# A change to a kernel

A Trainium2 kernel in raw Bass. Each change is traced through the code before it is run; then its result is given, and at the end why.

## The inputs

From the reference program:

~~~python
kernel_name = 'mk_adaln_attn_ffn_d1_seqx_r8_5a3939'
~~~

The reference program's inputs, by name, type and shape:

~~~text
x: float32 [32, 32, 512]
itok_B_0_30: int32 [32]
itok_B_0_7: int32 [32]
L0_cond_weights: float32 [32, 32, 32]
L0_attn_wq: float32 [512, 512]
L0_attn_wk: float32 [512, 512]
L0_attn_wv: float32 [512, 512]
L0_attn_wo: float32 [512, 512]
L0_cond2_W: float32 [512, 512]
L0_cond2_Wr: float32 [8, 512]
L0_cond2_A: float32 [8, 16, 512]
L0_cond2_B: float32 [8, 512, 16]
L0_ffn_up: float32 [16, 32, 128]
L0_ffn_down: float32 [16, 128, 32]
L0_ffn_perm: int32 [512]
~~~

## The kernel

This version passes the check below. Parts that the changes do not touch are left out, as marked.

~~~python
from contextlib import ExitStack
import numpy as np
import concourse.bass as bass
from concourse import mybir
F32 = mybir.dt.float32
F32R = mybir.dt.float32r
I32 = mybir.dt.int32
U32 = mybir.dt.uint32
BF16 = mybir.dt.bfloat16
ALU = mybir.AluOpType
ACT = mybir.ActivationFunctionType
AX_X = mybir.AxisListType.X
P = 128
B, T, D = 32, 32, 512
NH, HD = 32, 16
E, R = 8, 16
FH, FD, FM = 16, 32, 128
LANG_BIAS, SCALING = 5.0, 2.0
KC = D // P
TILES = B * T // P
BT = P // T
GT = 2
G = TILES // GT
N = GT * P
HC = P // HD
HG = HC // 2
XS = 3
MASKED = -1.0e30
NEVER = -3.0e38
# ... lines 30 to 36 stand in the diff
def constants():
    p = np.arange(P)
    c = np.zeros((P, CW), np.float32)
    def put(name, v):
        c[:, _AT[name][0]:_AT[name][1]] = v
    put("ident", np.eye(P))
    pos = np.arange(T, dtype=np.float32)
    theta = (np.float32(1.0) / np.float32(10000.0) ** (np.arange(0, HD, 2, dtype=np.float32) / np.float32(HD)))
    angle = np.outer(pos, theta.astype(np.float32)).astype(np.float32)
    by_row = angle[:, (p % HD) % (HD // 2)].T
    put("cos", np.cos(by_row))
    put("sin", np.where((p % HD < HD // 2)[:, None], -np.sin(by_row), np.sin(by_row)))
# ... lines 49 to 60 stand in the diff
            return ctx.enter_context(nc.sbuf_tensor(name, shape, dt))
        def sem(name):
            return ctx.enter_context(nc.semaphore(name))
        WT = {n: sb(f"{n}T", [P, 2, KC, D], F32R) for n in ("wq", "wk", "wv", "wo", "w2")}
        aT = sb("aT", [P, 2, KC, P], F32R)
        rT = sb("rT", [P, 2, KC, E], F32R)
        bT = sb("bT", [P, 2, D], F32R)
        dn = sb("dn", [P, FH, FD])
        unperm = sb("unperm", [P, KC, D], F32R)
        cst = sb("cst", [P, CW])
        mask_b = sb("mask_b", [P, T], BF16)
        ident_b = sb("ident_b", [P, P], BF16)
        xs = sb("xs", [P, XS, GT, D])
        wg = sb("wg", [P, TILES, T])
# ... lines 75 to 78 left out
        rot = sb("rot", [P, 2, N])
        kbd = sb("kbd", [P, GT, KC, BT, HG * T])
        vz = sb("vz", [P, GT, NH // 2, 3 * HD])
        pr = sb("pr", [P, 5, NH // 2, T])
        pbd = sb("pbd", [P, 2, NH // 2, BT, T])
        x1 = sb("x1", [P, 2, KC, N], F32R)
        y2 = sb("y2", [P, 2, KC, N], F32R)
        x2 = sb("x2", [P, KC, N])
        act = sb("act", [P, 2, 4, 2, N])
        small = sb("small", [P, 348])
# ... lines 89 to 107 stand in the diff
        lg = act_flat[0:E, 0:N]
        gex = act_flat[:, N:2 * N].rearrange("p (t e r) -> p t e r", t=GT, e=E)
# ... lines 110 to 112 left out
        def cut(*shape):
            n = int(np.prod(shape))
            v = small[:, _s[0]:_s[0] + n]
            _s[0] += n
            return v if len(shape) == 1 else v.rearrange("p (a b) -> p a b", a=shape[0])
        mx, sm = cut(4, NH // 2), cut(4, NH // 2)
        langf = cut(TILES)
        bias = cut(TILES, E)
        unused = cut(G)
# ... lines 122 to 128 stand in the diff
        BANKS = {"A": 2, "S": 2, "F": 4}
        rings = {r: [ctx.enter_context(nc.psum_tensor(f"ps_{r}{i}", [P, 512], F32)) for i in range(n)]
                 for r, n in BANKS.items()}
        full = {r: [sem(f"{r}{i}_full") for i in range(n)] for r, n in BANKS.items()}
        free = {r: [sem(f"{r}{i}_free") for i in range(n)] for r, n in BANKS.items()}
# ... lines 134 to 138 left out
            return "S", 4 * min(g + 2, G) + 2 * g + h
        F_AT = {}
# ... lines 141 to 153 stand in the diff
                   (_g, "XT", 0), (_g, "WO", 1))
        f_ffn(G - 2)
        f_fill((G - 1, "WO", 0), (G - 2, "UN", 0), (G - 1, "XT", 0), (G - 2, "UN", 1), (G - 1, "WO", 1))
        f_ffn(G - 1)
        f_fill((G - 1, "UN", 0), (G - 1, "UN", 1))
# ... lines 159 to 162 left out
        def prep(name, k=0):
            return Fi(name, k)
        COND, Q, K_, V = 0, 2, 4, 6
        def bank(item):
            r, n = item
            return rings[r][n % BANKS[r]]
        def wait_free(eng, item):
            r, n = item
            if n >= BANKS[r]:
                eng.wait_ge(free[r][n % BANKS[r]], n // BANKS[r])
        def wait_full(eng, item):
            r, n = item
            eng.wait_ge(full[r][n % BANKS[r]], n // BANKS[r] + 1)
# ... lines 176 to 183 stand in the diff
                wait_full(eng, S_scores(tile // GT, 2 * (tile % GT) + 1))
            else:
                eng.wait_ge(scored, (KC - 1) * tile + c + 1)
        def wait_pv(eng, n):
            tile, c = n // 4, n % 4
            if c == 3:
                wait_full(eng, PVi(tile // GT, tile % GT))
            else:
                eng.wait_ge(pv_done, 3 * tile + c + 1)
        def s_full(item):
            return full[item[0]][item[1] % BANKS[item[0]]]
        def s_free(item):
# ... lines 196 to 212 stand in the diff
        maxed, exped = sem("maxed"), sem("exped")
        mask_ready = sem("mask_ready")
        summed, recip, normed, turned = sem("summed"), sem("recip"), sem("normed"), sem("turned")
        pbd_zero, pbd_a, pv_done = sem("pbd_zero"), sem("pbd_a"), sem("pv_done")
        o_hi = sem("o_hi")
        x1_hi = sem("x1_hi")
        gstep, gex_ready = sem("gstep"), sem("gex_ready")
        gap, gexp = sem("gap"), sem("gexp")
        hg_hi, hg_ready = sem("hg_hi"), sem("hg_ready")
        y_hi = sem("y_hi")
        x_d = x.rearrange("(g t b) c d -> g (b c) t d", g=G, t=GT)
        out_d = out.rearrange("(g t b) c d -> g (b c) t d", g=G, t=GT)
        w_d = {"wq": wq, "wk": wk, "wv": wv, "wo": wo}
        block = ctx.enter_context(nc.Block())
        @block.sync
# ... lines 228 to 258 stand in the diff
                for t in range(GT):
                    wait_read(sp, Fi(g, "UN", t))
                    if g == G - 1:
                        sp.dma_start(out_d[g, :, t, :], xs[:, g % XS, t, :]).then_inc(d_out[g], 16)
                if g < G - 1:
                    sp.dma_start(out_d[g], xs[:, g % XS, :, :]).then_inc(d_out[g], 16)
                if g + XS < G:
                    sp.wait_ge(d_out[g], 16)
                    load_x(g + XS)
            for g in range(G):
                sp.wait_ge(d_out[g], 16 * GT if g == G - 1 else 16)
        @block.gpsimd
# ... lines 271 to 293 stand in the diff
                pool.wait_ge(rot_sin, n + 1)
                wait_read(pool, A(g, (Q, K_)[i // 2] + i % 2))
                pool.tensor_tensor(dst, dst, rv, ALU.add).then_inc(roped, 1)
            def k_blocks(g, t, c):
                n = 8 * g + 4 * t + c
                pool.wait_ge(roped, 4 * g + (4 if c >= 2 else 3))
                if g:
                    wait_scored(pool, n - GT * KC)
                kv = kr[:, c, P * t:P * t + P].rearrange("p (b s) -> p b s", b=BT)
                pool.tensor_tensor(
                    kbd[:, t, c, :, :].rearrange("p b (h s) -> p b h s", h=HG),
                    kv.unsqueeze(2).to_broadcast([P, BT, HG, T]),
                    con("head").unsqueeze(1).unsqueeze(3).to_broadcast([P, BT, HG, T]),
                    ALU.mult).then_inc(kbd_p, 1)
            def norm(g, i):
                n = 4 * g + i
                pool.wait_ge(recip, n + 1)
# ... lines 311 to 325 stand in the diff
                if g + 1 < G:
                    rope(g + 1, 0)
                norm(g, 2)
                norm(g, 3)
                if g + 1 < G:
                    for i in range(1, 4):
                        rope(g + 1, i)
                    for t in range(GT):
# ... lines 334 to 336 left out
        def _(pe):
            def mm3(dst, hi_l, lo_l, hi_r, lo_r, start, stop, skip=False):
# ... lines 339 to 356 stand in the diff
                it = A(g, COND + t)
                wait_free(pe, it)
                for c in range(KC):
                    last = pe.matmul(bank(it)[:, P * c:P * c + P], xs[:, g % XS, t, P * c:P * c + P],
                                     wbd[:, t, :, :], start=True, stop=True)
                last.then_inc(s_full(it), 1)
            def qk(g, name, first, i):
                W = WT[name]
                if name == "wq" and i == 0:
                    for t in range(GT):
                        wait_read(pe, A(g, COND + t))
                it = A(g, first + i)
                wait_free(pe, it)
# ... lines 370 to 375 stand in the diff
                last.then_inc(s_full(it), 1)
            def v(g, t):
                it = A(g, V + t)
                wait_free(pe, it)
                W = WT["wv"]
# ... lines 381 to 383 left out
                last.then_inc(s_full(it), 1)
            def scores(g, t):
                its = [S_scores(g, 2 * t + r) for r in range(2)]
                if g == 0 and t == 0:
                    pe.wait_ge(mask_ready, 2)
# ... lines 389 to 392 left out
                pe.wait_ge(roped, 4 * g + 4)
                for c in range(KC):
                    n = 8 * g + 4 * t + c
                    pe.wait_ge((kbd_v, kbd_p)[c % 2], n // 2 + 1)
                    for b in range(BT):
                        at = P * t + T * b
                        for r in range(2):
                            rows = slice(P // 2 * r, P // 2 * r + P // 2)
# ... lines 401 to 403 left out
                            if c == KC - 1 and b == BT - 1:
                                last.then_inc(s_full(its[r]), 1)
                    if c < KC - 1:
                        last.then_inc(scored, 1)
            def pv(g, t, c):
# ... lines 409 to 420 left out
                last.then_inc(pv_done if c < KC - 1 else s_full(it), 1)
            def wo_proj(g, t):
# ... lines 423 to 429 left out
                last.then_inc(s_full(it), 1)
            def turn_x1(g, t):
                it = Fi(g, "XT", t)
                wait_free(pe, it)
                wait_read(pe, Fi(g, "WO", t))
                for c in range(KC):
                    last = pe.transpose(bank(it)[:, P * c:P * c + P], xs[:, g % XS, t, P * c:P * c + P], ident)
                last.then_inc(s_full(it), 1)
            def lora_down(g):
                it = Fi(g, "LR")
                wait_free(pe, it)
                for t in range(GT):
                    wait_read(pe, Fi(g, "XT", t))
# ... lines 443 to 445 left out
                last.then_inc(s_full(it), 1)
# ... lines 447 to 451 left out
                last.then_inc(s_full(it), 1)
            def turn_logits(g):
# ... lines 454 to 458 left out
                last.then_inc(s_full(it), 1)
            def turn_gates(g):
# ... lines 461 to 466 left out
                last.then_inc(s_full(it), 1)
# ... lines 468 to 475 left out
            def experts_lora(g, i):
# ... lines 477 to 482 left out
                last.then_inc(s_full(it), 1)
            def ffn_up(g, r):
                wait_read(pe, Fi(g, "W", r))
                for c in (2 * r, 2 * r + 1):
                    for j in range(4):
# ... lines 488 to 490 left out
                        at = slice(FD * j, FD * j + FD)
                        last = pe.matmul(bank(it)[:, N * (c % 2):N * (c % 2) + N], upw[at, c, :], x2[at, c, :],
                                         start=True, stop=True)
                        if c % 2:
                            last.then_inc(s_full(it), 1)
            def ffn_down(g, c):
# ... lines 497 to 505 left out
                if c % 2:
                    last.then_inc(s_full(it), 1)
            def unpermute(g, t, halves=(0, 1)):
                it = Fi(g, "UN", t)
                for i in halves:
# ... lines 511 to 513 left out
                    for c in (2 * i, 2 * i + 1):
                        for part in range(2):
                            last = pe.matmul(bank(it)[:, :], y2[:, part, c, P * t:P * t + P], unperm[:, c, :],
                                             start=(c == 0 and part == 0), stop=(c == KC - 1 and part == 1),
# ... lines 518 to 567 stand in the diff
            for g in range(G):
                more = g + 1 < G
# ... lines 570 to 591 left out
                if g == 0:
# ... lines 593 to 597 left out
                    qk(1, "wk", K_, 1)
                    v(1, 0)
                    pv(0, 1, 0)
                    pv(0, 1, 1)
# ... lines 602 to 607 stand in the diff
                    qk(g + 1, "wk", K_, 1)
                    ffn_up(g - 1, 1)
# ... lines 610 to 638 left out
                if not more:
                    pv(g, 1, 2)
                    pv(g, 1, 3)
# ... lines 642 to 650 stand in the diff
            experts_base(G - 1, 0)
            turn_logits(G - 1)
# ... lines 653 to 661 left out
            for half in range(2):
                for t in range(GT):
                    unpermute(G - 1, t, (half,))
        @block.scalar
# ... lines 666 to 676 stand in the diff
                copy(xc[:, 0, :, P * t:P * t + P], bank(it)[:, :].rearrange("p (c n) -> p c n", c=KC)
                     ).then_inc(xc_hi, 1)
            def v_out(g, t):
                it = A(g, V + t)
                if g == 0 and t == 0:
                    sc.wait_ge(vz_zero, 1)
                if g:
                    wait_full(sc, PVi(g - 1, t))
                wait_full(sc, it)
                dst = vz[:, t, :, :].rearrange("p q (s f) -> p q s f", f=HD)[:, :, 0:3:2, :]
                copy(dst, bank(it)[:, :].rearrange("p (q s f) -> p q s f", s=2, f=HD)).then_inc(s_free(it), 1)
            def exp(g, i):
                wait_read(sc, S_scores(g, i))
                sc.activation(pr[:, i, :, :], pr[:, i, :, :], ACT.Exp, scale=float(HD) ** -0.5
                              ).then_inc(exped, 1)
            def gate_exp(g):
                sc.wait_ge(gap, g + 1)
                sc.activation(e2, e2, ACT.Exp).then_inc(gexp, 1)
            def gelu_table(g):
                sc.activation(unused[:, g:g + 1], con("pos"), ACT.Gelu)
            def h_out(g):
                it = Fi(g, "LH")
                wait_full(sc, it)
                copy(hs, bank(it)[:, 0:N]).then_inc(s_free(it), 1)
            def probs_block(g, t, i):
                n = 4 * g + 2 * t + i
                sc.wait_ge(turned, n + 1)
                if n >= 2:
                    wait_pv(sc, 2 * (n - 2) + 1)
                else:
                    sc.wait_ge(pbd_zero, 2)
                for b in range(BT):
                    at = slice(T * b, T * b + T)
                    last = copy(pbd[at, i, :, b, :], pT(2 * t + i)[at, :, :])
                last.then_inc(pbd_a, 1)
            def split_hi(it, dst, s):
                wait_full(sc, it)
                copy(dst, bank(it)[:, :].rearrange("p (c n) -> p c n", n=dst.shape[-1])).then_inc(s, 1)
            def gelu(g, r):
                for j in range(4):
                    it = Fi(g, "UP", r, j)
                    wait_full(sc, it)
                    if g and j == 0:
                        wait_full(sc, S_down(g - 1, r))
                    sc.activation(act[:, r, j, :, :], bank(it)[:, :].rearrange("p (h n) -> p h n", h=2), ACT.Gelu
                                  ).then_inc(s_free(it), 1)
            def x2_out(g):
                for i in range(2):
                    it = Fi(g, "W", i)
                    wait_full(sc, it)
                    copy(x2[:, 2 * i:2 * i + 2, :], bank(it)[:, :].rearrange("p (c n) -> p c n", n=N)
                         ).then_inc(s_free(it), 1)
            def y_out(g, i):
                split_hi(S_down(g, i), y2[:, 0, 2 * i:2 * i + 2, :], y_hi)
            def o_out(g, t):
# ... lines 732 to 757 stand in the diff
            for g in range(G):
                more = g + 1 < G
# ... lines 760 to 792 left out
                if more:
                    v_out(g + 1, 1)
# ... lines 795 to 800 stand in the diff
            h_out(G - 1)
# ... lines 802 to 809 left out
        def _(ve):
            steps = [0]
            def step(ins):
                steps[0] += 1
                ins.then_inc(setup, 1)
                ve.wait_ge(setup, steps[0])
            def split_lo(it, hi, lo, s_hi, n_hi):
                ve.wait_ge(s_hi, n_hi)
                src = bank(it)[:, 0:hi.free_size()]
                if len(hi.shape) == 3:
# ... lines 820 to 830 stand in the diff
            def blocks(g):
                ve.wait_ge(d_wg[g], 16 * GT)
                if g:
                    wait_full(ve, A(g - 1, COND + 1))
                for b in range(BT):
                    i = ve.tensor_scalar(wbd[:, :, b, :], wg[:, GT * g:GT * g + GT, :],
                                         con("seq")[:, b:b + 1], None, ALU.mult)
                i.then_inc(wbd_ready, 1)
            def rope(g, i):
                n = 4 * g + i
                it = A(g, (Q, K_)[i // 2] + i % 2)
# ... lines 842 to 852 stand in the diff
            def k_blocks(g, t, c):
                n = 8 * g + 4 * t + c
                ve.wait_ge(roped, 4 * g + (4 if c >= 2 else 3))
                if g:
                    wait_scored(ve, n - GT * KC)
                kv = kr[:, c, P * t:P * t + P].rearrange("p (b s) -> p b s", b=BT)
                ve.tensor_tensor(
                    kbd[:, t, c, :, :].rearrange("p b (h s) -> p b h s", h=HG),
                    kv.unsqueeze(2).to_broadcast([P, BT, HG, T]),
                    con("head").unsqueeze(1).unsqueeze(3).to_broadcast([P, BT, HG, T]),
                    ALU.mult).then_inc(kbd_v, 1)
            def max_shift(g, i):
                it = S_scores(g, i)
# ... lines 866 to 873 stand in the diff
                                 ALU.subtract).then_inc(s_free(it), 1)
            def sums(g, i):
                n = 4 * g + i
                ve.wait_ge(exped, n + 1)
                ve.tensor_reduce(sm[:, i, :], pr[:, i, :, :], AX_X, ALU.add).then_inc(summed, 1)
                ve.wait_ge(summed, n + 1)
                ve.reciprocal(mx[:, i, :], sm[:, i, :]).then_inc(recip, 1)
            def turn(g, i):
# ... lines 882 to 884 left out
                ve.transpose(pT(i), pr[:, i, :, :]).then_inc(turned, 1)
            def o_lo(g, t):
                at = slice(P * t, P * t + P)
                o = attn
                split_lo(PVi(g, t), o[:, 0, :, at], o[:, 1, :, at], o_hi, GT * g + t + 1)
            def add_x(g, t):
                it = Fi(g, "WO", t)
                wait_full(ve, it)
                ve.tensor_tensor(xs[:, g % XS, t, :], bank(it)[:, :], xs[:, g % XS, t, :], ALU.add
                                 ).then_inc(s_free(it), 1)
            def x1_lo(g, t):
                at = slice(P * t, P * t + P)
                split_lo(Fi(g, "XT", t), x1[:, 0, :, at], x1[:, 1, :, at], x1_hi, GT * g + t + 1)
            def logits_out(g):
                it = Fi(g, "LR")
                wait_full(ve, it)
                ve.tensor_copy(lg, bank(it)[0:E, 0:N]).then_inc(s_free(it), 1)
# ... lines 902 to 906 left out
            def gates_top(g):
                it = Fi(g, "LT")
                wide = [P, GT, E]
                def w(v):
                    return v.unsqueeze(2).to_broadcast(wide)
                experts_, experts16 = (con(n).unsqueeze(1).to_broadcast(wide) for n in ("expert", "expert16"))
                wait_full(ve, it)
                ve.tensor_tensor(L, bank(it)[:, 0:GT * E].rearrange("p (t e) -> p t e", t=GT),
                                 bias[:, GT * g:GT * g + GT, :], ALU.add).then_inc(s_free(it), 1)
# ... lines 916 to 926 left out
                ve.tensor_tensor(e2, m2, m1, ALU.subtract).then_inc(gap, 1)
            def gates_out(g):
                def w(v):
                    return v.unsqueeze(2).to_broadcast([P, GT, E])
# ... lines 931 to 937 left out
                ve.tensor_scalar(gex, cand.unsqueeze(3).to_broadcast([P, GT, E, R]), SCALING, None,
                                 ALU.mult).then_inc(gex_ready, 1)
            def gate_h(g):
# ... lines 941 to 943 left out
                ve.tensor_tensor(hgf, bank(it)[:, 0:N], hs, ALU.mult).then_inc(s_free(it), 1)
# ... lines 945 to 947 left out
                ve.tensor_tensor(hg[:, 1, :], hgf, hg[:, 0, :].bitcast(F32), ALU.subtract).then_inc(hg_ready, 1)
            def y_lo(g, i):
                at = slice(2 * i, 2 * i + 2)
                split_lo(S_down(g, i), y2[:, 0, at, :], y2[:, 1, at, :], y_hi, 2 * g + i + 1)
            def add_ffn(g, t):
                it = Fi(g, "UN", t)
# ... lines 954 to 1001 stand in the diff
                    if more:
# ... lines 1003 to 1007 left out
                if g:
# ... lines 1009 to 1016 stand in the diff
                if g:
# ... lines 1018 to 1039 left out
                if more:
                    rope(g + 1, 3)
                    for t in range(GT):
                        k_blocks(g + 1, t, 0)
                        k_blocks(g + 1, t, 2)
                o_lo(g, 0)
                if g:
# ... lines 1047 to 1052 stand in the diff
                    add_x(g, 0)
                    x1_lo(g, 0)
# ... lines 1055 to 1065 left out
            gate_h(G - 1)
            y_lo(G - 1, 0)
# ... lines 1068 to 1076 stand in the diff
    nc = _bacc.Bacc("TRN2", target_bir_lowering=False, num_devices=1,
                     dynamic_dma_scratch_size=4096)
    arrays, args = {}, []
    def give(name, a):
# ... lines 1081 to 1092 stand in the diff
    return r.results[0]["out_0"]
~~~

## The check

Each version is built for the chip and then run in the instruction-level simulator with its race detector on. The run must end, and the outputs must be finite and agree with the reference within bounds. A version can fail by a data race, a semaphore race, a deadlock, NaN or inf, wrong values, a read of memory that it has not written, or a refusal by the build. The simulator fills memory that was never written with NaN and refuses most reads of bytes that still belong to an earlier tile.

## Change 1, to the kernel above

~~~diff
--- before.py
+++ after.py
@@ -30,7 +30,7 @@
 _AT = {}
 _W = 0
 for _name, _n in [("ident", P), ("cos", T), ("sin", T), ("causal", T), ("head", HG), ("seq", BT),
-                  ("row", KC), ("pos", 1), ("expert", E), ("expert16", E)]:
+                  ("pos", 1), ("expert", E), ("expert16", E)]:
     _AT[_name] = (_W, _W + _n)
     _W += _n
 CW = _W
@@ -49,12 +49,11 @@
     put("causal", np.where(np.arange(T)[None] <= (p % T)[:, None], 0.0, MASKED))
     put("head", (p // HD % HG)[:, None] == np.arange(HG)[None])
     put("seq", (p // T)[:, None] == np.arange(BT)[None])
-    put("row", p[:, None] + P * np.arange(KC)[None])
     put("pos", (p % T)[:, None])
     put("expert", np.arange(E)[None])
     put("expert16", np.arange(E)[None] + 16)
     return c
-def build(nc, x, subj, lang, wcond, wq, wk, wv, wo, w2, wr, wa, wb, up, down, perm, consts, out):
+def build(nc, x, who, wcond, wq, wk, wv, wo, w2, wr, wa, wb, up, down, perm, consts, cols, out):
     ctx = ExitStack()
     with ctx:
         def sb(name, shape, dt=F32):
@@ -89,19 +88,22 @@
         idx = sb("idx", [P, TILES], U32)
         permc = sb("permc", [P, KC], I32)
         upw = sb("upw", [P, KC, FM])
-        raw_q = pbd[:, 0, :, :, :].rearrange("p b c d -> p (b c d)").rearrange("p (c k) -> p c k", c=KC)
-        raw_k = act[:, 0, :, :, :].rearrange("p a b n -> p (a b n)").rearrange("p (c k) -> p c k", c=KC)
-        raw_v = pr[:, 0:4, :, :].rearrange("p a b n -> p (a b n)").rearrange("p (c k) -> p c k", c=KC)
-        raw_a = raw_q[:, 0, :]
-        raw_b = raw_q[:, 1, :].rearrange("p (c e r) -> p c e r", c=KC, e=E)
-        raw_r = raw_q[:, 2, :]
-        raw_p = raw_q[:, 3, :].bitcast(I32)
-        pick = y2[:, :, :, :].rearrange("p s c n -> p (s c n)").rearrange("p (c k) -> p c k", c=KC)
-        raw_o = xs[:, 1:3, :, :].rearrange("p a t d -> p (a t) d")
-        raw_w2 = raw_k
-        bs = x1[:, :, 0:2, :].rearrange("p s a n -> p s (a n)")
+        def rows_of(tile):
+            return tile.rearrange("p (c k) -> p c k", c=KC)
+        raw = {"wq": rows_of(pbd[:, 0, :, :, :].rearrange("p b c d -> p (b c d)")),
+               "wk": rows_of(act[:, 0, :, :, :].rearrange("p a b n -> p (a b n)")),
+               "wv": rows_of(act[:, 1, :, :, :].rearrange("p a b n -> p (a b n)")),
+               "wo": rows_of(pr[:, 0:4, :, :].rearrange("p a b n -> p (a b n)")),
+               "w2": xs[:, 1:3, :, :].rearrange("p a t d -> p (a t) d")}
+        raw_a = rows_of(x2[:, 0:2, :].rearrange("p a n -> p (a n)"))
+        raw_b = rows_of(x2[:, 2:4, :].rearrange("p a n -> p (a n)"))
+        rot_odd = x2[:, 2:4, :]
+        col_no = kbd[:, 0, 0, :, :].rearrange("p b k -> p (b k)")
+        raw_r = rows_of(kbd[:, 0, 2, 0, 0:KC * E])
         attn = x1
         hg = y2[:, :, 0, :]
+        def rot_of(g, i):
+            return rot_odd if g == 0 and i % 2 else rot[:, :, :]
         def pT(i):
             return pr[:, (i - 1) % 5, :, :]
         act_flat = act[:, 0, :, :, :].rearrange("p a b n -> p (a b n)")
@@ -122,7 +124,8 @@
         L, eq, cand, oh1, oh2 = (cut(GT, E) for _ in range(5))
         L2 = cut(GT, E)
         m1, m2, i1, e2, g1, g2 = (cut(GT) for _ in range(6))
-        ids = rot[:, 0, 0:2 * B].bitcast(I32).rearrange("p (a b) -> p a b", a=2)
+        permf = cut(KC)
+        ids = sb("ids", [P, 2, TILES], I32)
         def con(name):
             return cst[:, _AT[name][0]:_AT[name][1]]
         ident = con("ident")
@@ -141,13 +144,11 @@
         def f_fill(*names):
             for name in names:
                 F_AT[name] = len(F_AT)
-        PREP = {"wq": KC, "wk": KC, "wv": KC, "wo": KC, "unperm": KC, "w2": KC, "b": 2, "a": 1, "r": 1}
-        for _n, _k in PREP.items():
-            f_fill(*((_n, k) for k in range(_k)))
+        f_fill(*(("w2", k) for k in range(KC)))
         def f_ffn(g):
             f_fill((g, "XT", 1), (g, "LR"), (g, "LH"), (g, "W", 0), (g, "LT"), (g, "W", 1), (g, "GTR"))
             f_fill(*((g, "UP", r, j) for r in range(2) for j in range(4)))
-        f_fill((0, "PV", 0), (0, "PV", 1), (0, "WO", 0), (0, "XT", 0), (0, "WO", 1))
+        f_fill((0, "PV", 0), (0, "PV", 1), ("b", 0), (0, "WO", 0), (0, "XT", 0), (0, "WO", 1))
         for _g in range(1, G - 1):
             f_ffn(_g - 1)
             f_fill((_g, "PV", 0), (_g, "PV", 1), (_g - 1, "UN", 0), (_g - 1, "UN", 1), (_g, "WO", 0),
@@ -176,8 +177,9 @@
         def wait_read(eng, item):
             r, n = item
             eng.wait_ge(free[r][n % BANKS[r]], n // BANKS[r] + 1)
-        def wait_prep(eng, name, n=4):
-            wait_read(eng, prep(name, n - 1))
+        W_AT = {"wq": 0, "wk": 2, "wv": 4, "wo": 6, "a": 8, "r": 9}
+        def wait_w(eng, name, n=2):
+            eng.wait_ge(w_lo, W_AT[name] + n)
         def wait_scored(eng, n):
             tile, c = n // KC, n % KC
             if c == KC - 1:
@@ -196,17 +198,17 @@
             return free[item[0]][item[1] % BANKS[item[0]]]
         d_x = [sem(f"d_x{g}") for g in range(G)]
         d_cst, d_ids, d_permc = sem("d_cst"), sem("d_ids"), sem("d_permc")
-        d_w = {n: sem(f"d_{n}") for n in ("wq", "wk", "wv", "wo", "w2")}
-        d_wq2 = sem("d_wq2")
-        d_lora, d_up, d_dn, d_wg = sem("d_lora"), sem("d_up"), sem("d_dn"), [sem(f"d_wg{g}") for g in range(G)]
+        d_w = {n: sem(f"d_{n}") for n in ("wq", "wk", "wv", "wo", "w2", "a", "b", "r")}
+        d_wq2, d_cols = sem("d_wq2"), sem("d_cols")
+        d_up, d_dn, d_wg = sem("d_up"), sem("d_dn"), [sem(f"d_wg{g}") for g in range(G)]
+        w_hi, w_lo = sem("w_hi"), sem("w_lo")
         d_out = [sem(f"d_out{g}") for g in range(G)]
         idx_ready = sem("idx_ready")
         setup = sem("setup")
         wbd_ready = sem("wbd_ready")
         vz_zero = sem("vz_zero")
         prep_hi = sem("prep_hi")
-        pick_ready = sem("pick_ready")
-        bs_hi, bs_ready = sem("bs_hi"), sem("bs_ready")
+        unperm_ready = sem("unperm_ready")
         xc_hi = sem("xc_hi")
         rot_shuf, rot_sin, roped = sem("rot_shuf"), sem("rot_sin"), sem("roped")
         kbd_v, kbd_p, scored = sem("kbd_v"), sem("kbd_p"), sem("scored")
@@ -228,31 +230,23 @@
         def _(sp):
             def load_x(g):
                 sp.dma_start(xs[:, g % XS, :, :], x_d[g]).then_inc(d_x[g], 16)
-            def load_w(name, dst):
-                sp.dma_start(dst, w_d[name].rearrange("(c p) k -> p c k", p=P)).then_inc(d_w[name], 16)
+            def load_w(name):
+                sp.dma_start(raw[name], w_d[name].rearrange("(c p) k -> p c k", p=P)).then_inc(d_w[name], 16)
             sp.dma_start(cst[:, :], consts).then_inc(d_cst, 16)
             wq_rows = wq.rearrange("(c p) k -> p c k", p=P)
-            for h, landed in ((slice(0, D // 2), d_w["wq"]), (slice(D // 2, D), d_wq2)):
-                sp.dma_start(raw_q[:, :, h], wq_rows[:, :, h]).then_inc(landed, 16)
+            sp.dma_start(raw["wq"][:, 0:2, :], wq_rows[:, 0:2, :]).then_inc(d_w["wq"], 16)
             load_x(0)
-            with nc.allow_non_contiguous_dma(reason="512 indices, once"):
-                sp.dma_start(permc[:, :], perm.rearrange("(c p) -> p c", p=P)).then_inc(d_permc, 16)
-            sp.wait_ge(d_wg[0], 16 * GT)
-            load_w("wk", raw_k)
-            load_w("wv", raw_v)
-            load_w("wo", raw_o)
-            wait_prep(sp, "wq")
-            sp.dma_start(raw_a, wa.rearrange("e r d -> (e r) d")).then_inc(d_lora, 16)
-            for c in range(KC):
-                sp.dma_start(raw_b[:, c, :, :], wb[:, P * c:P * c + P, :].rearrange("e p r -> p e r")
-                             ).then_inc(d_lora, 16)
-            sp.dma_start(raw_r[0:E, :], wr).then_inc(d_lora, 16)
-            sp.dma_start(raw_p, perm.partition_broadcast(P)).then_inc(d_lora, 16)
-            for j in range(4):
-                sp.dma_start(upw[FD * j:FD * j + FD, :, :],
-                             up.rearrange("(c j) d m -> j d c m", j=4)[j]).then_inc(d_up, 16)
-            sp.dma_start(dn[:, :, :], down.rearrange("h m d -> m h d")).then_inc(d_dn, 16)
-            wait_prep(sp, "wo")
+            sp.dma_start(raw["wq"][:, 2:4, :], wq_rows[:, 2:4, :]).then_inc(d_wq2, 16)
+            load_w("wk")
+            load_w("wv")
+            load_w("wo")
+            sp.dma_start(col_no, cols).then_inc(d_cols, 16)
+            sp.dma_start(raw_a, wa.rearrange("(c p) k -> p c k", p=P)).then_inc(d_w["a"], 16)
+            with nc.allow_non_contiguous_dma(reason="the router's eight columns, once"):
+                sp.dma_start(raw_r, wr.rearrange("(c p) k -> p c k", p=P)).then_inc(d_w["r"], 16)
+            sp.dma_start(upw[:, :, :], up).then_inc(d_up, 16)
+            sp.dma_start(dn[:, :, :], down).then_inc(d_dn, 16)
+            wait_read(sp, prep("w2", KC - 1))
             load_x(1)
             load_x(2)
             for g in range(G):
@@ -271,23 +265,22 @@
         def _(pool):
             pool.memset(vz[:, :, :, :], 0.0).then_inc(vz_zero, 1)
             pool.memset(pbd[:, 1, :, :, :], 0.0).then_inc(pbd_zero, 1)
-            pool.wait_ge(idx_ready, 1)
-            for t in range(TILES):
-                pool.indirect_dma_start(out=wg[:, t, :], out_offset=None,
-                                        in_=wcond.rearrange("s c d -> (s c) d"),
-                                        in_offset=bass.IndirectOffsetOnAxis(ap=idx[:, t:t + 1], axis=0)
-                                        ).then_inc(d_wg[t // GT], 16)
-            pool.wait_ge(d_permc, 16)
-            wait_prep(pool, "wk")
-            for c in range(KC):
-                pool.indirect_dma_start(out=raw_w2[:, c, :], out_offset=None, in_=w2,
-                                        in_offset=bass.IndirectOffsetOnAxis(
-                                            ap=permc[:, c:c + 1].bitcast(U32), axis=0)
-                                        ).then_inc(d_w["w2"], 16)
+            def cond_rows(g):
+                for t in range(GT * g, GT * g + GT):
+                    pool.indirect_dma_start(out=wg[:, t, :], out_offset=None,
+                                            in_=wcond.rearrange("s c d -> (s c) d"),
+                                            in_offset=bass.IndirectOffsetOnAxis(ap=idx[:, t:t + 1], axis=0)
+                                            ).then_inc(d_wg[g], 16)
+            def perm_rows(dst, src, landed):
+                for c in range(KC):
+                    pool.indirect_dma_start(out=dst[:, c, :], out_offset=None, in_=src,
+                                            in_offset=bass.IndirectOffsetOnAxis(
+                                                ap=permc[:, c:c + 1].bitcast(U32), axis=0)
+                                            ).then_inc(landed, 16)
             def rope(g, i):
                 n = 4 * g + i
                 dst = (qr, kr)[i // 2][:, 2 * (i % 2):2 * (i % 2) + 2, :].rearrange("p c (b d) -> p (c b) d", d=T)
-                rv = rot[:, :, :].rearrange("p c (b d) -> p (c b) d", d=T)
+                rv = rot_of(g, i).rearrange("p c (b d) -> p (c b) d", d=T)
                 pool.wait_ge(rot_shuf, n + 1)
                 pool.tensor_tensor(rv, rv, con("sin").unsqueeze(1).to_broadcast([P, 2 * N // T, T]),
                                    ALU.mult).then_inc(rot_sin, 1)
@@ -311,15 +304,21 @@
                 pool.tensor_tensor(pr[:, i, :, :], pr[:, i, :, :],
                                    mx[:, i, :].unsqueeze(2).to_broadcast([P, NH // 2, T]),
                                    ALU.mult).then_inc(normed, 1)
+            pool.wait_ge(idx_ready, 1)
+            cond_rows(0)
+            pool.wait_ge(d_permc, 16)
+            perm_rows(raw["w2"], w2, d_w["w2"])
+            cond_rows(1)
             for i in range(4):
                 rope(0, i)
             for t in range(GT):
                 k_blocks(0, t, 1)
                 k_blocks(0, t, 3)
-            wait_full(pool, prep("r"))
-            pool.wait_ge(bs_ready, 1)
-            pool.wait_ge(pick_ready, KC)
+            wait_w(pool, "wq")
             pool.memset(pbd[:, 0, :, :, :], 0.0).then_inc(pbd_zero, 1)
+            perm_rows(raw_b, wb, d_w["b"])
+            cond_rows(2)
+            cond_rows(3)
             for g in range(G):
                 norm(g, 0)
                 norm(g, 1)
@@ -339,18 +338,21 @@
                 pe.matmul(dst, hi_l, hi_r, start=start, stop=False, skip_group_check=skip)
                 pe.matmul(dst, hi_l, lo_r, start=False, stop=False, skip_group_check=skip)
                 return pe.matmul(dst, lo_l, hi_r, start=False, stop=stop, skip_group_check=skip)
-            def prep_w(name, raw):
-                pe.wait_ge(d_w[name], 64 if name == "w2" else 16)
-                if name == "wq":
-                    pe.wait_ge(d_cst, 16)
+            def prep_w2():
+                pe.wait_ge(d_w["w2"], 16 * KC)
                 for k in range(KC):
-                    if name == "wq" and k == KC // 2:
-                        pe.wait_ge(d_wq2, 16)
-                    it = prep(name, k)
+                    it = prep("w2", k)
                     wait_free(pe, it)
                     for c in range(KC):
-                        last = pe.transpose(bank(it)[:, P * c:P * c + P], raw[:, c, P * k:P * k + P], ident)
+                        last = pe.transpose(bank(it)[:, P * c:P * c + P], raw["w2"][:, c, P * k:P * k + P], ident)
                     last.then_inc(s_full(it), 1)
+            def prep_b():
+                it = prep("b")
+                pe.wait_ge(d_w["b"], 16 * KC)
+                wait_free(pe, it)
+                for c in range(KC):
+                    last = pe.transpose(bank(it)[:, P * c:P * c + P], raw_b[:, c, :], ident)
+                last.then_inc(s_full(it), 1)
             def cond(g, t):
                 pe.wait_ge(d_x[g], 16)
                 pe.wait_ge(wbd_ready, g + 1)
@@ -370,6 +372,8 @@
                 for h in range(2):
                     c = 2 * i + h
                     for k in range(KC):
+                        if g == 0 and c == 0 and k % 2 == 0:
+                            wait_w(pe, name, k // 2 + 1)
                         last = mm3(bank(it)[:, N * h:N * h + N],
                                    W[:, 0, k, P * c:P * c + P], W[:, 1, k, P * c:P * c + P],
                                    xc[:, 0, k, :], xc[:, 1, k, :], k == 0, k == KC - 1)
@@ -518,50 +522,17 @@
                                              skip_group_check=True)
                     if i == 1:
                         last.then_inc(s_full(it), 1)
-            def prep_b():
-                pe.wait_ge(bs_ready, 1)
-                for part in range(2):
-                    it = prep("b", part)
-                    wait_free(pe, it)
-                    for c in range(KC):
-                        last = pe.matmul(bank(it)[:, :], bs[:, part, P * c:P * c + P],
-                                         pick[:, c, :], start=(c == 0), stop=(c == KC - 1))
-                    last.then_inc(s_full(it), 1)
-            def prep_ar():
-                for name, raw, n in (("a", raw_a, P), ("r", raw_r[0:E, :], E)):
-                    it = prep(name)
-                    wait_free(pe, it)
-                    for k in range(KC):
-                        last = pe.transpose(bank(it)[:, n * k:n * k + n], raw[:, P * k:P * k + P],
-                                            ident[0:n, 0:n])
-                    last.then_inc(s_full(it), 1)
-            prep_w("wq", raw_q)
+            pe.wait_ge(d_cst, 16)
             cond(0, 0)
             cond(0, 1)
-            prep_w("wk", raw_k)
-            wait_prep(pe, "wq")
             qk(0, "wq", Q, 0)
-            prep_w("wv", raw_v)
             qk(0, "wq", Q, 1)
-            wait_prep(pe, "wk")
             qk(0, "wk", K_, 0)
-            prep_w("wo", raw_o)
             qk(0, "wk", K_, 1)
-            for k in range(KC):
-                it = prep("unperm", k)
-                wait_free(pe, it)
-                for c in range(KC):
-                    if k == 0:
-                        pe.wait_ge(pick_ready, c + 1)
-                    last = pe.transpose(bank(it)[:, P * c:P * c + P], pick[:, c, P * k:P * k + P].bitcast(F32), ident)
-                last.then_inc(s_full(it), 1)
-            prep_w("w2", raw_w2)
-            prep_b()
-            wait_prep(pe, "wv")
+            prep_w2()
+            wait_w(pe, "wv")
             v(0, 0)
             scores(0, 0)
-            prep_ar()
-            wait_prep(pe, "wo")
             v(0, 1)
             cond(1, 0)
             cond(1, 1)
@@ -602,6 +573,8 @@
                     v(1, 1)
                     pv(0, 1, 2)
                     pv(0, 1, 3)
+                    prep_b()
+                    wait_w(pe, "wo")
                 elif more:
                     qk(g + 1, "wk", K_, 0)
                     ffn_up(g - 1, 0)
@@ -642,9 +615,11 @@
                     unpermute(g - 1, 1)
                 wo_proj(g, 1)
                 if g == 0:
-                    wait_prep(pe, "r", 1)
-                    pe.wait_ge(d_up, 64)
-                    wait_prep(pe, "unperm")
+                    wait_read(pe, prep("w2", KC - 1))
+                    wait_read(pe, prep("b"))
+                    wait_w(pe, "r", 1)
+                    pe.wait_ge(unperm_ready, KC)
+                    pe.wait_ge(d_up, 16)
                     pe.wait_ge(d_dn, 16)
             turn_x1(G - 1, 1)
             lora_down(G - 1)
@@ -666,11 +641,15 @@
         def _(sc):
             def copy(dst, src):
                 return sc.activation(dst, src, ACT.Copy)
-            def prep_his(name, n, dst):
-                for k in range(n):
-                    it = prep(name, k)
-                    wait_full(sc, it)
-                    copy(dst(k), bank(it)[:, 0:dst(k).free_size()]).then_inc(prep_hi, 1)
+            def w_his(name, src, dst, landed):
+                for h, got in enumerate(landed):
+                    if got is not None:
+                        sc.wait_ge(got, 16)
+                    rows = slice(KC // len(landed) * h, KC // len(landed) * h + KC // len(landed))
+                    copy(dst[:, 0, rows, :], src[:, rows, :]).then_inc(w_hi, 1)
+            def turned_hi(it, dst):
+                wait_full(sc, it)
+                copy(dst, bank(it)[:, :]).then_inc(prep_hi, 1)
             def cond_hi(g, t):
                 it = A(g, COND + t)
                 wait_full(sc, it)
@@ -732,26 +711,18 @@
                 split_hi(PVi(g, t), attn[:, 0, :, P * t:P * t + P], o_hi)
             def x1_out(g, t):
                 split_hi(Fi(g, "XT", t), x1[:, 0, :, P * t:P * t + P], x1_hi)
-            sc.dma_start(ids[:, 0, :], subj.partition_broadcast(P)).then_inc(d_ids, 16)
-            sc.dma_start(ids[:, 1, :], lang.partition_broadcast(P)).then_inc(d_ids, 16)
-            prep_his("wq", KC, lambda k: WT["wq"][:, 0, k, :])
+            sc.dma_start(ids[:, :, :], who).then_inc(d_ids, 16)
+            sc.dma_start(permc[:, :], perm).then_inc(d_permc, 16)
+            w_his("wq", raw["wq"], WT["wq"], (d_w["wq"], d_wq2))
             cond_hi(0, 0)
             cond_hi(0, 1)
-            prep_his("wk", KC, lambda k: WT["wk"][:, 0, k, :])
-            prep_his("wv", KC, lambda k: WT["wv"][:, 0, k, :])
-            prep_his("wo", KC, lambda k: WT["wo"][:, 0, k, :])
-            sc.wait_ge(d_lora, 16 * (3 + KC))
-            copy(bs[:, 0, :], raw_q[:, 1, :]).then_inc(bs_hi, 1)
+            for name in ("wk", "wv", "wo"):
+                w_his(name, raw[name], WT[name], (d_w[name], None))
+            w_his("a", raw_a, aT, (d_w["a"],))
+            w_his("r", raw_r, rT, (d_w["r"],))
             for k in range(KC):
-                it = prep("unperm", k)
-                wait_full(sc, it)
-                copy(unperm[:, k, :], bank(it)[:, :]).then_inc(s_free(it), 1)
-            prep_his("w2", KC, lambda k: WT["w2"][:, 0, k, :])
-            wait_full(sc, prep("b", 0))
-            copy(bT[:, 0, :], bank(prep("b", 0))[:, :]).then_inc(s_free(prep("b", 0)), 1)
+                turned_hi(prep("w2", k), WT["w2"][:, 0, k, :])
             v_out(0, 0)
-            prep_his("a", 1, lambda k: aT[:, 0, :, :].rearrange("p a b -> p (a b)"))
-            prep_his("r", 1, lambda k: rT[:, 0, :, :].rearrange("p a b -> p (a b)"))
             v_out(0, 1)
             cond_hi(1, 0)
             cond_hi(1, 1)
@@ -795,6 +766,8 @@
                 else:
                     x1_out(g, 0)
                 o_out(g, 1)
+                if g == 0:
+                    turned_hi(prep("b"), bT[:, 0, :])
                 if more:
                     x1_out(g, 0)
             x1_out(G - 1, 1)
@@ -820,11 +793,12 @@
                     src = src.rearrange("p (c n) -> p c n", n=hi.shape[-1])
                 wait_full(ve, it)
                 ve.tensor_tensor(lo, src, hi.bitcast(F32), ALU.subtract).then_inc(s_free(it), 1)
-            def prep_los(name, n, w):
-                his = F_AT[name, 0] - sum(n for w, n in (("unperm", KC), ("b", 2)) if F_AT[name, 0] > F_AT[w, 0])
-                for k in range(n):
-                    it = prep(name, k)
-                    split_lo(it, w(k, 0), w(k, 1), prep_hi, his + k + 1)
+            def w_los(name, src, dst, n):
+                for h in range(n):
+                    rows = slice(KC // n * h, KC // n * h + KC // n)
+                    ve.wait_ge(w_hi, W_AT[name] + h + 1)
+                    ve.tensor_tensor(dst[:, 1, rows, :], src[:, rows, :], dst[:, 0, rows, :].bitcast(F32),
+                                     ALU.subtract).then_inc(w_lo, 1)
             def cond_lo(g, t):
                 at = slice(P * t, P * t + P)
                 split_lo(A(g, COND + t), xc[:, 0, :, at], xc[:, 1, :, at], xc_hi, GT * g + t + 1)
@@ -842,11 +816,13 @@
                 dst = (qr, kr)[i // 2][:, 2 * (i % 2):2 * (i % 2) + 2, :].rearrange("p c (b d) -> p (c b) d", d=T)
                 src = bank(it)[:, :]
                 wait_full(ve, it)
-                if n:
+                if g == 0 and n > 1:
+                    ve.wait_ge(roped, n - 1)
+                elif g:
                     ve.wait_ge(roped, n)
                 half = HD // 2
                 order = [(j + half) if j % HD < half else (j - half) for j in range(32)]
-                ve.stream_shuffle(rot[:, :, :].rearrange("p c n -> p (c n)"), src, order).then_inc(rot_shuf, 1)
+                ve.stream_shuffle(rot_of(g, i).rearrange("p c n -> p (c n)"), src, order).then_inc(rot_shuf, 1)
                 ve.tensor_tensor(dst, src.rearrange("p (c d) -> p c d", d=T),
                                  con("cos").unsqueeze(1).to_broadcast([P, 2 * N // T, T]), ALU.mult
                                  ).then_inc(s_free(it), 1)
@@ -866,8 +842,6 @@
                 n = 4 * g + i
                 src = bank(it)[:, :].rearrange("p (h s) -> p h s", s=T)
                 wait_full(ve, it)
-                if n == 0:
-                    wait_prep(ve, "b", 1)
                 ve.tensor_reduce(mx[:, i, :], src, AX_X, ALU.max).then_inc(maxed, 1)
                 ve.wait_ge(maxed, n + 1)
                 ve.tensor_tensor(pr[:, i, :, :], src, mx[:, i, :].unsqueeze(2).to_broadcast([P, NH // 2, T]),
@@ -954,48 +928,42 @@
                 wait_full(ve, it)
                 ve.tensor_tensor(xs[:, g % XS, t, :], bank(it)[:, :], xs[:, g % XS, t, :], ALU.add
                                  ).then_inc(s_free(it), 1)
-            ve.wait_ge(d_ids, 32)
+            ve.wait_ge(d_ids, 16)
             ve.wait_ge(d_cst, 16)
-            ve.tensor_copy(mask_b[:, :], con("causal")
-                           ).then_inc(mask_ready, 1)
-            ve.tensor_copy(ident_b[:, :], ident).then_inc(mask_ready, 1)
-            for b in range(BT):
-                at = slice(T * b, T * b + T)
-                i = ve.tensor_scalar(idx[at, :], ids[at, 0, b:B:BT], float(T), con("pos")[at, :],
-                                     ALU.mult, ALU.add)
-            i.then_inc(idx_ready, 1)
-            for b in range(BT):
-                at = slice(T * b, T * b + T)
-                i = ve.tensor_copy(langf[at, :], ids[at, 1, b:B:BT])
-            step(i)
+            ve.tensor_scalar(idx[:, :], ids[:, 0, :], float(T), con("pos"), ALU.mult, ALU.add).then_inc(idx_ready, 1)
+            step(ve.tensor_copy(langf, ids[:, 1, :]))
             step(ve.tensor_tensor(bias, con("expert").unsqueeze(1).to_broadcast([P, TILES, E]),
                                   langf.unsqueeze(2).to_broadcast([P, TILES, E]), ALU.is_equal))
             step(ve.tensor_scalar(bias, bias, LANG_BIAS, None, ALU.mult))
+            ve.tensor_copy(mask_b[:, :], con("causal")).then_inc(mask_ready, 1)
+            ve.tensor_copy(ident_b[:, :], ident).then_inc(mask_ready, 1)
+            ve.wait_ge(d_permc, 16)
+            step(ve.tensor_copy(permf, permc[:, :]))
+            w_los("wq", raw["wq"], WT["wq"], 2)
             blocks(0)
-            prep_los("wq", KC, lambda k, s: WT["wq"][:, s, k, :])
             cond_lo(0, 0)
             cond_lo(0, 1)
-            prep_los("wk", KC, lambda k, s: WT["wk"][:, s, k, :])
-            blocks(1)
+            w_los("wk", raw["wk"], WT["wk"], 2)
             rope(0, 0)
-            prep_los("wv", KC, lambda k, s: WT["wv"][:, s, k, :])
-            ve.wait_ge(d_lora, 16 * (3 + KC))
+            w_los("wv", raw["wv"], WT["wv"], 2)
+            rope(0, 1)
+            w_los("wo", raw["wo"], WT["wo"], 2)
+            rope(0, 2)
+            ve.wait_ge(d_cols, 16)
             for c in range(KC):
-                ve.tensor_scalar(pick[:, c, :], raw_p, con("row")[:, c:c + 1], None, ALU.is_equal
-                                 ).then_inc(pick_ready, 1)
-            rope(0, 1)
-            rope(0, 2)
-            prep_los("wo", KC, lambda k, s: WT["wo"][:, s, k, :])
+                ve.tensor_scalar(unperm[:, c, :], col_no, permf[:, c:c + 1], None, ALU.is_equal
+                                 ).then_inc(unperm_ready, 1)
+            w_los("a", raw_a, aT, 1)
+            w_los("r", raw_r, rT, 1)
             rope(0, 3)
-            ve.wait_ge(bs_hi, 1)
-            ve.tensor_tensor(bs[:, 1, :], raw_q[:, 1, :], bs[:, 0, :].bitcast(F32), ALU.subtract
-                             ).then_inc(bs_ready, 1)
-            prep_los("w2", KC, lambda k, s: WT["w2"][:, s, k, :])
+            ve.wait_ge(unperm_ready, KC)
+            wait_w(ve, "r", 1)
             for t in range(GT):
                 k_blocks(0, t, 0)
                 k_blocks(0, t, 2)
-            wait_full(ve, prep("b", 1))
-            ve.tensor_copy(bT[:, 1, :], bank(prep("b", 1))[:, :]).then_inc(s_free(prep("b", 1)), 1)
+            blocks(1)
+            for k in range(KC):
+                split_lo(prep("w2", k), WT["w2"][:, 0, k, :], WT["w2"][:, 1, k, :], prep_hi, k + 1)
             for g in range(G):
                 more = g + 1 < G
                 if g:
@@ -1009,8 +977,6 @@
                     logits_out(g - 1)
                     gates_top(g - 1)
                 else:
-                    prep_los("a", 1, lambda k, s: aT[:, s, :, :].rearrange("p a b -> p (a b)"))
-                    prep_los("r", 1, lambda k, s: rT[:, s, :, :].rearrange("p a b -> p (a b)"))
                     cond_lo(1, 0)
                     cond_lo(1, 1)
                 max_shift(g, 2)
@@ -1047,6 +1013,8 @@
                     y_lo(g - 1, 1)
                 if more:
                     o_lo(g, 1)
+                    if g == 0:
+                        split_lo(prep("b"), bT[:, 0, :], bT[:, 1, :], prep_hi, KC + 1)
                     if g:
                         add_ffn(g - 1, 0)
                         add_ffn(g - 1, 1)
@@ -1068,9 +1036,24 @@
             y_lo(G - 1, 1)
             add_ffn(G - 1, 0)
             add_ffn(G - 1, 1)
-_INS = ["x", "itok_B_0_30", "itok_B_0_7", "L0_cond_weights", "L0_attn_wq", "L0_attn_wk", "L0_attn_wv",
-        "L0_attn_wo", "L0_cond2_W", "L0_cond2_Wr", "L0_cond2_A", "L0_cond2_B", "L0_ffn_up", "L0_ffn_down",
-        "L0_ffn_perm"]
+_INS = ["x", "ids", "L0_cond_weights", "L0_attn_wq", "L0_attn_wk", "L0_attn_wv", "L0_attn_wo", "L0_cond2_W",
+        "L0_cond2_Wr", "L0_cond2_A", "L0_cond2_B", "L0_ffn_up", "L0_ffn_down", "L0_ffn_perm"]
+def laid_out(inputs):
+    a = {n: np.asarray(inputs[n]) for n in inputs}
+    heads = np.array([(16 * r + 4 * c + h) * HD + d for c in range(KC) for r in range(2) for h in range(HG)
+                      for d in range(HD)])
+    seq_at = (BT * np.arange(TILES)[None] + (np.arange(P) // T)[:, None])
+    a["ids"] = np.stack([a["itok_B_0_30"][seq_at], a["itok_B_0_7"][seq_at]], axis=1)
+    for n in ("L0_attn_wq", "L0_attn_wk"):
+        a[n] = a[n][heads].T
+    for n in ("L0_attn_wv", "L0_attn_wo", "L0_cond2_Wr"):
+        a[n] = a[n].T
+    a["L0_cond2_A"] = a["L0_cond2_A"].reshape(E * R, D).T
+    a["L0_cond2_B"] = a["L0_cond2_B"].transpose(1, 0, 2).reshape(D, E * R)
+    a["L0_ffn_up"] = a["L0_ffn_up"].reshape(KC, 4, FD, FM).transpose(1, 2, 0, 3).reshape(P, KC, FM)
+    a["L0_ffn_down"] = a["L0_ffn_down"].transpose(1, 0, 2)
+    a["L0_ffn_perm"] = a["L0_ffn_perm"].reshape(KC, P).T
+    return a
 def kernel(**inputs):
     import concourse.bacc as _bacc
     from concourse.bass_utils import run_bass_kernel_spmd as _run
@@ -1081,12 +1064,11 @@
         a = np.ascontiguousarray(a)
         arrays[name] = a
         args.append(nc.dram_tensor(name, a.shape, mybir.dt.from_np(a.dtype), kind="ExternalInput").ap())
-    rows = np.array([(16 * r + 4 * c + h) * HD + d for c in range(KC) for r in range(2) for h in range(HG)
-                     for d in range(HD)])
+    given = laid_out(inputs)
     for name in _INS:
-        a = inputs[name]
-        give(f"in_{name}", a[rows] if name in ("L0_attn_wq", "L0_attn_wk") else a)
+        give(f"in_{name}", given[name])
     give("constants", constants())
+    give("columns", np.broadcast_to(np.arange(D, dtype=np.float32), (P, D)))
     args.append(nc.dram_tensor("out_0", (B, T, D), F32, kind="ExternalOutput").ap())
     build(nc, *args)
     r = _run(nc, [arrays], core_ids=[0])
~~~

### Trace

1. Hunks in order.
- Constants: drops `row`, so `CW` shrinks by 4 columns.
- `build` signature: `who` replaces `subj, lang`; `cols` is added.
- Raw views: wq in `pbd[:,0]`, wk/wv in `act[:,0]`/`act[:,1]`, wo in `pr[:,0:4]`, w2 in `xs[:,1:3]`, a/b in halves of `x2`, `col_no` and `raw_r` in `kbd`. `rot_odd` shares `x2[:,2:4]`.
- `permf` is cut from `small`; `ids` becomes its own tensor.
- F ring: starts with four w2 items; `b` sits between PV and WO.
- Semaphores: `w_hi`, `w_lo`, `d_cols`, `unperm_ready`; `W_AT`, `wait_w`.
- sync, gpsimd, PE, scalar and vector prologues: weights arrive transposed from the host, so PE turns only w2 and b.
- Host: `laid_out`, new argument list.

2. Host layout. Is `WT` unchanged in meaning? The old turn gave `WT[p,k,o] = w[o,128k+p]`; now `raw[p,c,o] = wT[128c+p,o]`, the same. `heads` is the old `rows`. `wa` becomes [512,128], `wr` [512,8], `wb` [512,128], each matching `"(c p) k -> p c k"` or a row gather. `up` reshaped (4,4,32,128) and transposed (1,2,0,3) puts `32j+d` on partitions, as the four old DMAs did. `seq_at = 4*tile + p//32` equals the old `b:B:BT` slices. The argument order in `_INS`, then constants, columns, out, matches `build`.

3. `unperm`. Old: `pick[p,c,j] = (perm[j]==128c+p)`, turned, giving `unperm[p,k,col] = (perm[128k+p]==col)`. New: `col_no == permf[:,c:c+1]`, with `permc[p,c]=perm[128c+p]`. Equal. `permf` is fp32 and its copy goes through `step`, which waits on completion, so the same-engine scalar hazard the Trainium skill describes on the VectorE page is covered. For `bT`, row gather then transpose gives `bT[er,128c+p]=wb[perm[128c+p],er]`, the old product.

4. Space. `small`: 128+8+64+4 = 204; five cuts of 16 = 284; `L2` 300; six of 2 = 312; `permf` 316, under 348. SBUF is tight, so bytes: WT 81920, aT 4096, rT 256, bT 4096, dn 2048, unperm 8192, cst 249*4 = 996, masks 320, xs 12288, wg 1024, `rot` 2048, kbd 16384, vz 6144, pr 10240, pbd 16384, x1 and y2 16384, x2 4096, act 16384, small 1392, idx/permc/upw 2096, ids 64: 206852. Lines 75-78 are left out; `wbd`, `xc`, `qr`, `kr` as used need 1024+8192+8192 = 17408, giving 224260. The Trainium skill's SBUF page gives 229376 active bytes; less the 4096 scratch is 225280. About 1 KB remains, and net growth is 48 bytes. It fits.

5. `w_hi`/`w_lo` counts. Scalar order: wq 2, wk 2, wv 2, wo 2, a 1, r 1; vector has the same order. `W_AT` is 0,2,4,6,8,9, so `wait_w("r",1)` means 10, the final total. `qk` waits at k=0 for one half and at k=2 for two, only at `c == 0`, which is the first column block of i=0. Each half covers two k rows. Consistent. Waiting on `w_lo` also proves the hi copy, because vector waits `w_hi` before each subtraction.

6. Reuse of raw buffers.
- `pbd[:,0]`: pool does `wait_w(pool, "wq")`, then the memset. Both readers are done.
- `pr[:,0:4]`: `max_shift(0,0)` writes after vector's `wait_w(ve, "r", 1)`, so wo readers are done.
- `act`: later writers follow PE's `wait_w` for wv or wo through the attention chain, or are vector itself.
- `xs[:,1:3]`: `wait_read(sp, prep("w2", KC - 1))` precedes `load_x(1)`. Bank 3's free increment follows the last turn, and PE turns are in order.
- `kbd[:,0,0]` and `kbd[:,0,2]`: vector waits `unperm_ready` 4 and `w_lo` 10 before its c=0,2 blocks. Pool writes only c=1,3.

7. Is `rot_odd` still read when the `wb` gather lands on the same `x2[:,2:4]`? Pool's last read is the add of `rope(0,3)`, incrementing `roped` to 4. Pool's `k_blocks(0,t,3)` waits `roped` ≥ 4, and `perm_rows(raw_b, ...)` is issued after it. Vector's last write there is the shuffle for n=3, which pool waited for by `rot_shuf` 4. Ordered by semaphores, not by queue position. Next, `x2_out(0)` overwrites x2: its `W` items follow PE's g=0 waits `wait_read(pe, prep("b"))` and `wait_w(pe, "r", 1)`, which cover PE's reads of `raw_b` and both readers of `raw_a`.

8. Rope alternation. n=0 uses `rot`, n=1 `rot_odd`, both without waits and both first uses. n=2 waits `roped` ≥ 1, the add that released `rot`; n=3 waits 2, which released `rot_odd`. For g=1, n=4 waits 4. Right counts. `rot_of` gives pool and vector the same view.

9. F ring. w2 0-3, PV 4 and 5, b 6, WO0 7, XT0 8, WO1 9, then XT1 10. `prep_b` uses bank 2, waiting free ≥ 1 from w2 k=2. XT1 on bank 2 waits free ≥ 2, which comes from `split_lo(prep("b"), ...)`. PE runs `prep_b` after `pv(0,1,3)`. Scalar turns it after `o_out(0,1)`, vector after `o_lo(0,1)`; all three agree. `prep_hi` is 1-4 for w2, 5 for b, matching `KC + 1`. Whether the left-out lines between place a `wo_proj(0,0)` before `wait_w(pe, "wo")` is not printed; F order puts b before WO0.

10. Deadlock search. Vector needs `w_hi` 2, which scalar gives before `cond_hi`. `blocks(0)` needs `cond_rows(0)`, needing only `idx_ready`. PE `cond` then feeds `cond_hi`/`cond_lo`. Scalar's copies through r need only sync DMAs, which are now issued without waits. K0 needs bank A0 freed by `rope(0,0)`; K1 needs `rope(0,1)`. `prep_w2` needs `d_w["w2"]` 64: four gathers after `d_permc`, whose DMA scalar issues first. `v(0,0)` needs `rope(0,2)`, needing pool's first add. `cond(1,0)` needs `d_x[1]` (after w2's splits), `wbd_ready` 2, and bank 0 freed by `v_out(0,0)`; scalar's w2 copies precede that and depend on nothing later. `d_w["b"]` is issued before pool's norms. No cycle appears.

11. First reads and totals. `d_ids` has one DMA, 16; `d_up` one, 16; `d_cols` 16; each `d_wg[g]` two gathers, 32; `d_w["b"]` four, 64. Each waits for its full total. Pool's constants are ordered through `rot_shuf` from vector, which waited `d_cst`; PE waits `d_cst` itself. Before PE's g=0 exit, the waits cover w2, b, a, r, `unperm`, up and dn.

12. Weighing. No fault was met. The riskiest new access is the `wb` gather into `x2[:,2:4]` over `rot_odd`, closed by `pool.wait_ge(roped, 4 * g + (4 if c >= 2 else 3))` at c=3. Residual doubt lies in the left-out lines and the thin SBUF margin. The forecast is a pass.

Verdict before the run: it passes the check (chance of passing: 84 in 100).

### Result

The version passed the check. It also gave the right result on a Trainium2 chip.

## Why change 1 passed

A near version failed with a data race:

~~~text
RaceCondition: Single-core race (core 0)
WRITE(kbd) without proper synchronization with prior op READ(kbd) which is DVE instruction #31, but this WRITE is only synchronized with DVE instructions through #27.
Prior Instruction I-2798 : DVE TensorScalarPtr out=[dt.float32r@unperm_set+1536:[[2048, 128], [1, 512]]] in=[dt.float32@kbd_set:[[4096, 128], [1, 512]], dt.float32@small_set+315:[[348, 128], [1, 1]]] op0=AluOpType.is_equal reverse0=False op1=AluOpType.bypass reverse1=False apply_transpose=False is_tensor_scalar_addr=False is_scalar_tensor_tensor=False is_tensor_tensor_scan=False negate_second_output=False  update:S[unperm_ready]++1
[cut]
~~~

From that version to this one:

~~~diff
--- before.py
+++ after.py
@@ -957,4 +957,6 @@
             w_los("r", raw_r, rT, 1)
             rope(0, 3)
+            ve.wait_ge(unperm_ready, KC)
+            wait_w(ve, "r", 1)
             for t in range(GT):
                 k_blocks(0, t, 0)
~~~

The place that broke in the near version is the reuse of `kbd` as scratch. `col_no` lies in `kbd[:, 0, 0, :, :]` and is read by the four `is_equal` instructions that write `unperm`. `raw_r` lies in `kbd[:, 0, 2, 0, 0:KC * E]` and is read by scalar's copy and by `w_los("r", raw_r, rT, 1)`. Vector's `k_blocks(0, t, 0)` and `k_blocks(0, t, 2)` then overwrite both places.

Two lines guard these places: `ve.wait_ge(unperm_ready, KC)` and `wait_w(ve, "r", 1)`. The first waits for the instruction that the message names. The second waits for `w_lo` at 10. Each subtraction first waits for `w_hi`, so this covers scalar's copy too.

The near version lacks exactly these lines. Its message names I-2798, reading `small_set+315`. `permf` starts at column 312, so this is the c=3 read of `col_no`. The cut message does not name the writer, but in the first group only vector's `k_blocks(0, 0, 0)` writes that place. Its `roped` wait of 3 reaches only to `rope(0, 2)`, which counts as instructions #26 and #27; the four `is_equal` reads are #28 to #31.

The rule comes from the message: issue order on the Vector queue did not count, and the write had to be synchronized with instruction #31, not just through #27. The skill page on VectorE says its DRAIN is no data-visibility fence, but measures read-after-write, not this order. Removing only one of the two waits was not run. The message shows the need of a wait that reaches #31; as for `raw_r`, `k_blocks(0, 0, 2)` also waits for `roped` at 4, which follows `rope(0, 3)` and so the read in `w_los("r", raw_r, rT, 1)`.

The trace in hindsight. The forecast was right. Step 6 decided it: it closed `kbd` with `unperm_ready` 4 and `w_lo` 10, the two waits the near version lacks. Step 12 ranked the `wb` gather riskiest instead; no run tests that gather unprotected.

Step 6 is false in closing `act` with "or are vector itself": the near run shows same-engine order is not enough. `wait_w(ve, "r", 1)` covers those reads, and the `roped` wait of 3 already did, since they come before #27.

Step 10 is false in "Scalar's copies through r need only sync DMAs": from wk on they stand behind `cond_hi(0, 0)` and `cond_hi(0, 1)`, which wait for PE.

Step 4 guessed the left-out `wbd`, `xc`, `qr`, `kr`; steps 9 and 10 rested partly on left-out ring lines. The pass settles the space and place of `wo_proj` doubts for this build.

To carry over. When setup data is parked in a buffer that the main loop overwrites, check that a wait of the overwriting engine (or, for its own reads, an explicit drain) covers the last read, even when that reader ran on the same Vector queue.
